# A change to a kernel

A Trainium2 kernel in raw Bass. Each change is traced through the code before it is run; then its result is given, and at the end why.

## The inputs

From the reference program:

~~~python
kernel_name = 'mk_gnn_ffn_d2_gnn_r8_2027c5'
~~~

The reference program's inputs, by name, type and shape:

~~~text
x: float32 [1250, 512]
src: int32 [41250]
dst: int32 [41250]
L0_gnn_wc: float32 [512, 512]
L0_gnn_wn: float32 [512, 512]
L0_gnn_bias: float32 [512]
L0_ffn_ln_g: float32 [512]
L0_ffn_ln_b: float32 [512]
L0_ffn_Wq: float32 [512, 512]
L0_ffn_Wk: float32 [512, 512]
L0_ffn_Wv: float32 [512, 512]
L0_ffn_Wo: float32 [512, 512]
L0_ffn_qn_g: float32 [64]
L0_ffn_kn_g: float32 [64]
L0_ffn_gate_W: float32 [512, 8]
L0_ffn_gate_b: float32 [8]
L0_ffn_W1: float32 [8, 512, 256]
L0_ffn_b1: float32 [8, 256]
L0_ffn_W2: float32 [8, 256, 512]
L0_ffn_b2: float32 [8, 512]
L1_gnn_W_self: float32 [512, 512]
L1_gnn_W_neigh: float32 [512, 512]
L1_gnn_bias: float32 [512]
L1_gnn_gamma: float32 [512]
L1_gnn_beta: float32 [512]
L1_ffn_pos_w: float32 [512, 1, 3]
L1_ffn_pos_b: float32 [512]
L1_ffn_qkv_w: float32 [1536, 512]
L1_ffn_qkv_b: float32 [1536]
L1_ffn_wo_w: float32 [512, 512]
L1_ffn_wo_b: float32 [512]
~~~

## The kernel

This version passes the check below. Parts that the changes do not touch are left out, as marked.

~~~python
from contextlib import ExitStack
import concourse.bass as bass
from concourse import mybir
F32 = mybir.dt.float32
F16 = mybir.dt.float16
F32R = mybir.dt.float32r
I32 = mybir.dt.int32
ALU = mybir.AluOpType
ACT = mybir.ActivationFunctionType
AX_X = mybir.AxisListType.X
P = 128
N = 1250
NT = (N + P - 1) // P
NP = NT * P
TAIL = N - (NT - 1) * P
D = 512
KD = D // P
H = 8
DH = D // H
HP = H // 2
# ... lines 21 to 27 stand in the diff
EX = 8
FF = 256
FB = EX * FF // P
EPS = 1e-5
L2_EPS = 1e-12
MASKED = -1e30
TAKEN = -3e38
CH = 320
NCH = NP // CH
BANK = 512
def pieces(n, most=BANK):
    return [(a, min(most, n - a)) for a in range(0, n, most)]
class Stage:
    def __init__(self, nc, m, ctx, name):
        m.stages += 1
        self.nc, self.ctx, self.name = nc, ctx, f"{name}{m.stages}"
    def signals(self, names):
        return [self.ctx.enter_context(self.nc.semaphore(f"{self.name}_{n}")) for n in names.split()]
    def sb(self, name, shape, dt=F32):
        return self.ctx.enter_context(self.nc.sbuf_tensor(f"{self.name}_{name}", shape, dt))
    def psum(self, name, shape):
        return self.ctx.enter_context(self.nc.psum_tensor(f"{self.name}_{name}", shape, F32))
def load_consts(nc, m, io):
    with ExitStack() as ctx:
        s = Stage(nc, m, ctx, "ld")
        (s_zeroed, s_nodes, s_made, s_small) = s.signals(
            "zeroed nodes made small")
        ruler_i = s.sb("ruler_i", [P, NP], I32)
        block = ctx.enter_context(nc.Block())
        @block.sync
        def _(sp):
            x = io["x"]
            sp.wait_ge(s_zeroed, 1)
            sp.dma_start(m.X[0:TAIL, NT - 1, :], x[(NT - 1) * P:N, :]).then_inc(s_nodes, 16)
            for a in (0, 3, 6):
                sp.dma_start(m.X[:, a:a + 3, :], x[a * P:(a + 3) * P, :].rearrange("(t p) d -> p t d", p=P)
                             ).then_inc(s_nodes, 16)
            sp.wait_ge(s_nodes, 64)
        @block.scalar
        def _(act):
            for vec, name in ((m.bias0, "L0_gnn_bias"), (m.bias1, "L1_gnn_bias"), (m.gamma1, "L1_gnn_gamma"),
                              (m.beta1, "L1_gnn_beta"), (m.wo_b, "L1_ffn_wo_b")):
                act.dma_start(vec[:, :], io[name].rearrange("(a d) -> a d", a=1).broadcast_to([P, D])
                              ).then_inc(s_small, 16)
            act.dma_start(m.v_b[:, :], io["L1_ffn_qkv_b"][2 * D:3 * D].rearrange("(a d) -> a d", a=1)
                          .broadcast_to([P, D])).then_inc(s_small, 16)
            act.wait_ge(s_small, 96)
        @block.gpsimd
        def _(pool):
            pool.memset(m.identf[:, :], 0.0).then_inc(s_made, 1)
            pool.memset(m.causal[:, :], 0.0).then_inc(s_made, 1)
            pool.memset(m.padded[:, :], 0.0).then_inc(s_made, 1)
# ... lines 80 to 88 stand in the diff
                               base=0, pattern=[[-1, P]], channel_multiplier=1).then_inc(s_made, 1)
# ... lines 90 to 101 stand in the diff
                if t == 0:
                    dve.wait_ge(s_nodes, 64)
                dve.bn_stats(m.stats[:, t, :], m.X[:, t, :])
def norm_scales(nc, m, twice=False):
    with ExitStack() as ctx:
        s = Stage(nc, m, ctx, "ns")
        (s_step, s_root) = s.signals(
            "step root")
        tmp = s.sb("tmp", [P, 3, NT])
        block = ctx.enter_context(nc.Block())
        @block.scalar
        def _(act):
            act.wait_ge(s_step, NT)
            act.activation(tmp[:, 0, :], m.mv[:, :, 1], ACT.Sqrt, bias=m.eps[:, 0:1]).then_inc(s_root, 1)
            if twice:
                act.wait_ge(s_step, NT + 3)
                act.activation(tmp[:, 2, :], tmp[:, 1, :], ACT.Sqrt, bias=m.eps[:, 0:1]).then_inc(s_root, 1)
        @block.vector
        def _(dve):
            for t in range(NT):
                dve.bn_aggr(m.mv[:, t, :], m.stats[:, t, :]).then_inc(s_step, 1)
            dve.wait_ge(s_root, 1)
            dve.reciprocal(m.scale[:, :], tmp[:, 0, :]).then_inc(s_step, 1)
            n = NT + 1
            dve.wait_ge(s_step, n)
            if twice:
                dve.tensor_tensor(tmp[:, 1, :], m.mv[:, :, 1], m.scale[:, :], ALU.mult).then_inc(s_step, 1)
                dve.wait_ge(s_step, n + 1)
                dve.tensor_tensor(tmp[:, 1, :], tmp[:, 1, :], m.scale[:, :], ALU.mult).then_inc(s_step, 1)
                dve.wait_ge(s_root, 2)
                dve.reciprocal(tmp[:, 2, :], tmp[:, 2, :]).then_inc(s_step, 1)
                dve.wait_ge(s_step, n + 3)
                dve.tensor_tensor(m.scale[:, :], m.scale[:, :], tmp[:, 2, :], ALU.mult).then_inc(s_step, 1)
# ... lines 135 to 138 left out
def count_edges(nc, m, io, ahead):
    with ExitStack() as ctx:
        s = Stage(nc, m, ctx, "ce")
        (s_blank, s_edges, s_cast, s_turned, s_cols, s_onehot, s_used, s_closed, s_drained, s_flipped,
         s_kept, s_tiles, s_plan, s_lined, s_row, s_far) = s.signals(
            "blank edges cast turned cols onehot used closed drained flipped kept tiles plan lined row far")
# ... lines 145 to 162 left out
        block = ctx.enter_context(nc.Block())
# ... lines 164 to 168 left out
        def _(sp):
            sp.wait_ge(s_blank, 1)
            for n, name in enumerate(("src", "dst")):
                e = io[name]
                for g in range(EG):
                    rows = min(P, full - g * P)
# ... lines 175 to 182 left out
        def _(pool):
            pool.iota(tile_i[:, :], [[P, EG]], base=0, channel_multiplier=1).then_inc(s_tiles, 1)
        @block.vector
        def _(dve):
# ... lines 187 to 207 left out
            tiles = tile_f[:, :].unsqueeze(1).broadcast_to([P, NT, EG])
# ... lines 209 to 294 left out
        def _(act):
            for opened in (s_drained, s_kept):
                act.sem_inc(opened, 1)
            with act.Fori(0, NT) as j:
                act.wait_ge(s_closed, j + 1)
                act.activation(m.A[:, bass.ds(j, 1), :], ps_a[:, 0:NP], ACT.Copy,
                               accum_out=m.deg_d[:, bass.ds(j, 1)]).then_inc(s_drained, 1)
            with act.Fori(0, NT) as j:
                act.wait_ge(s_flipped, j + 1)
                act.activation(m.AT[:, bass.ds(j, 1), :], ps_a[:, 0:NP], ACT.Copy,
                               accum_out=m.deg_s[:, bass.ds(j, 1)]).then_inc(s_kept, 1)
# ... lines 306 to 308 left out
        (s_rows, s_high) = s.signals(
            "rows high")
        block = ctx.enter_context(nc.Block())
        @block.scalar
        def _(act):
            for t in range(NT):
                act.activation(xn[:, t, :], m.X[:, t, :], ACT.Identity, bias=m.shift[:, t:t + 1],
                               scale=m.scale[:, t:t + 1]).then_inc(s_rows, 1)
        @block.vector
        def _(dve):
            for t in range(NT):
                dve.wait_ge(s_rows, t + 1)
                dve.tensor_copy(hi[:, t, :], xn[:, t, :]).then_inc(s_high, 1)
        @block.gpsimd
        def _(pool):
            for t in range(NT):
                pool.wait_ge(s_high, t + 1)
                pool.tensor_tensor(lo[:, t, :], xn[:, t, :], hi[:, t, :], ALU.subtract)
# ... lines 327 to 332 left out
        block = ctx.enter_context(nc.Block())
        @block.tensor
        def _(pe):
            with pe.Fori(0, NCH) as c:
                for f in range(KD):
                    pe.wait_ge(s_kept_a if f % 2 else s_kept_v, 2 * c + 1)
                    for t in range(NT):
                        for part in (hi, lo):
                            mm = pe.matmul(ps[:, f, 0:CH], part[:, t, f * P:(f + 1) * P],
                                           adj[:, t, bass.ts(c, CH)],
                                           start=(t == 0 and part is hi), stop=(t == NT - 1 and part is lo))
                    mm.then_inc(s_summed, 1)
        @block.vector
        def _(dve):
            for opened in (s_kept_v,):
                dve.sem_inc(opened, 1)
            with dve.Fori(0, NCH) as c:
                for f in (0, 2):
                    dve.wait_ge(s_summed, KD * c + f + 1)
                    dve.tensor_copy(agg[:, f, bass.ts(c, CH)], ps[:, f, 0:CH]).then_inc(s_kept_v, 1)
        @block.scalar
        def _(act):
            for opened in (s_kept_a,):
                act.sem_inc(opened, 1)
            with act.Fori(0, NCH) as c:
                for f in (1, 3):
                    act.wait_ge(s_summed, KD * c + f + 1)
                    act.copy(agg[:, f, bass.ts(c, CH)], ps[:, f, 0:CH]).then_inc(s_kept_a, 1)
def graph_rows(nc, m, xn, agg, w_own, w_near, deg, bias, affine=None):
    with ExitStack() as ctx:
# ... lines 363 to 373 left out
        inv = s.sb("inv", [P, NT])
        ps_t = s.psum("ps_t", [P, 2, KD, P])
        ps_n = s.psum("ps_n", [P, 2, BANK])
        ps_o = s.psum("ps_o", [P, 2, BANK])
        block = ctx.enter_context(nc.Block())
        @block.gpsimd
        def _(pool):
            with pool.Fori(0, NT // 2) as i:
                for u in range(2):
                    pool.wait_ge(s_free_t, 2 * i + 1)
                    pool.tensor_copy(xs[:, u, :], xn[:, bass.ds(2 * i + u, 1), :]).then_inc(s_rows_in, 1)
        @block.scalar
        def _(act):
            with act.Fori(0, NT // 2) as i:
                for u in range(2):
                    t = 2 * i + u
                    act.wait_ge(s_near_done, 2 * i + 1)
                    act.copy(near[:, u, :, :], agg[:, :, bass.ts(t, P)]).then_inc(s_near_in, 1)
                    if affine:
                        act.wait_ge(s_step, 9 * t + 4)
                        act.activation(sc[:, u, 0:1], mv[:, u, 1:2], ACT.Sqrt, bias=m.eps[:, 0:1]
                                       ).then_inc(s_root, 1)
# ... lines 396 to 419 left out
        def _(dve):
# ... lines 421 to 432 left out
            with dve.Fori(0, NT // 2) as i:
                for u in range(2):
                    t = 2 * i + u
                    hs, x_t = hsum[:, u, :], m.X[:, bass.ds(t, 1), :]
# ... lines 437 to 467 left out
        (s_turned, s_kept) = s.signals(
            "turned kept")
        ps = s.psum("ps", [P, 2, KD, P])
        block = ctx.enter_context(nc.Block())
        work = [(raw, out, b) for raw, out in zip(raws, outs) for b in range(raw.shape[1])]
        @block.tensor
        def _(pe):
            for n, (raw, out, b) in enumerate(work):
                if n >= 2:
                    pe.wait_ge(s_kept, n - 1)
                for k in range(KD):
                    mm = pe.transpose(ps[:, n % 2, k, :], raw[:, b, k * P:(k + 1) * P], m.identf[:, :])
                mm.then_inc(s_turned, 1)
        @block.vector
        def _(dve):
            for n, (raw, out, b) in enumerate(work):
                dve.wait_ge(s_turned, n + 1)
                dve.tensor_copy(out[:, :, b * P:(b + 1) * P], ps[:, n % 2, :, :]).then_inc(s_kept, 1)
def causal_qkv(nc, m, io, QO, KT, V):
    with ExitStack() as ctx:
# ... lines 488 to 501 left out
        ps_t = s.psum("ps_t", [P, 2, KD, P])
# ... lines 503 to 505 left out
        block = ctx.enter_context(nc.Block())
# ... lines 507 to 518 left out
        def _(act):
# ... lines 520 to 523 left out
            with act.Fori(0, NT // 2) as i:
                for u in range(2):
                    t = 2 * i + u
                    act.wait_ge(s_turned, 2 * i + 1)
                    act.activation(hn[:, u, :], m.X[:, bass.ds(t, 1), :], ACT.Identity,
                                   bias=m.shift[:, bass.ds(t, 1)], scale=m.scale[:, bass.ds(t, 1)]
# ... lines 530 to 546 left out
        def _(dve):
# ... lines 548 to 552 left out
            with dve.Fori(0, NT // 2) as i:
                for u in range(2):
# ... lines 555 to 557 left out
                    for k in range(KD):
                        ins = dve.tensor_scalar(ht[:, u, k, :], ps_t[:, u, k, :], gains[:, k:k + 1],
# ... lines 560 to 577 left out
        def _(pool):
            pool.memset(V[:, :, :].rearrange("p t (h c) -> p (t h) c", h=H)[:, :, DH:DH + 1], 1.0)
# ... lines 580 to 607 left out
def attention(nc, m, QO, KT, V, top, ahead=None):
# ... lines 609 to 613 left out
    before = [0]
# ... lines 615 to 617 left out
    with ExitStack() as ctx:
# ... lines 619 to 638 left out
        ps_t = s.psum("ps_t", [P, BANK])
        ps_o = s.psum("ps_o", [P, BANK])
        block = ctx.enter_context(nc.Block())
# ... lines 642 to 668 left out
        def _(pool):
# ... lines 670 to 688 left out
            def subtract(i, n):
# ... lines 690 to 708 left out
        def _(pe):
# ... lines 710 to 722 left out
            def turn(i, n, g):
# ... lines 724 to 761 left out
        def _(act):
            for opened in (s_exp, s_kept) + ((s_rest,) if top else ()):
                act.sem_inc(opened, 1)
            def exponentials(i, n):
                width = place(n)[2] if not top else N
                act.wait_ge(s_maxed, SN * i + n + 1)
                if top:
                    act.wait_ge(s_read, SN * i + n + 2)
                act.wait_ge(s_turned, GN * i + before[max(n - 1, 0)] + 1)
                act.activation(ex[:, n % 2, 0:width], ps_s[n % 2][:, 0:width], ACT.Exp,
                               bias=negm[:, n % 2:n % 2 + 1]).then_inc(s_exp, 1)
# ... lines 773 to 777 left out
            def keep(i, n):
                for g, (a, w) in enumerate(place(n)[3]):
                    act.wait_ge(s_turned, GN * i + before[n] + g + 2)
                    if g == 0:
                        act.wait_ge(s_o_done, SN * i + max(n - 1, 0) + 1)
                    act.copy(pt[:, n % 2, a:a + w], ps_t[:, 0:w]).then_inc(s_kept, 1)
# ... lines 784 to 799 left out
        def _(dve):
            for opened in (s_o_kept,) + ((s_topped, s_read) if top else ()):
                dve.sem_inc(opened, 1)
            def largest(i, n):
# ... lines 804 to 806 left out
                logits = ps_s[n % 2]
                dve.wait_ge(s_scored, count + 2)
                if not top:
                    own = logits[:, t * P:(t + 1) * P]
                    dve.tensor_tensor(own, own, m.causal[:, :], ALU.add).then_inc(s_masked, 1)
                    dve.wait_ge(s_masked, count + 1)
                    dve.wait_ge(s_exp, SN * i + max(n - 1, 0) + 1)
                    dve.tensor_reduce(nm, logits[:, 0:width], AX_X, ALU.max, negate=True).then_inc(s_maxed, 1)
                    return
                dve.sem_inc(s_passed, 1)
                dve.max(m8[:, 0, :], logits[:, 0:N]).then_inc(s_masked, 1)
                dve.wait_ge(s_masked, 2 * count + 1)
                dve.wait_ge(s_rest, SN * i + max(n - 1, 0) + 1)
                dve.tensor_scalar(nm, m8[:, 0, 0:1], -1.0, None, ALU.mult).then_inc(s_maxed, 1)
                dve.wait_ge(s_probs, SN * i + max(n - 1, 0) + 1)
                dve.sem_inc(s_passed, 1)
                dve.match_replace(left[:, n % 2, :], m8[:, 0, :], logits[:, 0:N], TAKEN).then_inc(s_read, 1)
# ... lines 824 to 826 left out
                dve.sem_inc(s_passed, 1)
                dve.max(m8[:, 1, :], left[:, n % 2, :]).then_inc(s_masked, 1)
                dve.wait_ge(s_masked, 2 * count + 2)
                dve.sem_inc(s_passed, 1)
                dve.match_replace(left[:, n % 2, :], m8[:, 1, :], left[:, n % 2, :], TAKEN).then_inc(s_topped, 1)
            def divide(i, n):
# ... lines 833 to 835 left out
                    for h in range(2):
                        dve.wait_ge(s_fetched[h], 64 * i + 64)
                dve.wait_ge(s_o_kept, SN * i + max(n - 1, 0) + 1)
                dve.reciprocal(rsum[:, n % 2:n % 2 + 1], ps_o[:, DH:DH + 1]).then_inc(s_step, 1)
                dve.wait_ge(s_step, SN * i + n + 1)
                dve.tensor_scalar(QO[:, bass.ds(i, 1), t * P + half * DH:t * P + (half + 1) * DH],
                                  ps_o[:, 0:DH], rsum[:, n % 2:n % 2 + 1], None, ALU.mult).then_inc(s_o_kept, 1)
            ahead = 2
            def pair(i, last):
                for n in range(SN):
                    if not last or n + ahead < SN:
                        largest(i, n + ahead)
                    divide(i, n)
# ... lines 849 to 1006 stand in the diff
        (s_small, s_rows, s_turned, s_cols, s_edge, s_mid, s_step) = s.signals(
            "small rows turned cols edge mid step")
        z = s.sb("z", [P, KD, NP + 2])
        zn = s.sb("zn", [P, 2, D])
        taps = s.sb("taps", [P, KD, 4])
        ps_t = s.psum("ps_t", [P, 2, KD, P])
        block = ctx.enter_context(nc.Block())
        @block.sync
        def _(sp):
            sp.dma_start(taps[:, :, 0:3], io["L1_ffn_pos_w"].rearrange("(k p) a c -> p k (a c)", p=P)
                         ).then_inc(s_small, 16)
            sp.dma_start(taps[:, :, 3:4], io["L1_ffn_pos_b"].rearrange("(k p a) -> p k a", p=P, a=1)
                         ).then_inc(s_small, 16)
            sp.wait_ge(s_small, 32)
        @block.tensor
        def _(pe):
            for opened in (s_turned,):
                pe.sem_inc(opened, 1)
            with pe.Fori(0, NT // 2) as i:
                for u in range(2):
                    pe.wait_ge(s_rows, 2 * i + u + 1)
                    pe.wait_ge(s_cols, 2 * i + 1)
                    for k in range(KD):
                        mm = pe.transpose(ps_t[:, u, k, :], zn[:, u, k * P:(k + 1) * P], m.identf[:, :])
                    mm.then_inc(s_turned, 1)
        @block.scalar
        def _(act):
            with act.Fori(0, NT // 2) as i:
                for u in range(2):
                    t = 2 * i + u
                    act.wait_ge(s_turned, 2 * i + 1)
                    act.activation(zn[:, u, :], m.X[:, bass.ds(t, 1), :], ACT.Identity,
                                   bias=m.shift[:, bass.ds(t, 1)], scale=m.scale[:, bass.ds(t, 1)]
                                   ).then_inc(s_rows, 1)
            act.wait_ge(s_small, 32)
            act.wait_ge(s_edge, 2)
            for k in range(KD):
                act.activation(ct[:, k, :], z[:, k, 1:NP + 1], ACT.Identity, scale=taps[:, k, 1:2],
                               bias=taps[:, k, 3:4]).then_inc(s_mid, 1)
        @block.vector
        def _(dve):
            for opened in (s_cols,):
                dve.sem_inc(opened, 1)
            with dve.Fori(0, NT // 2) as i:
                for u in range(2):
                    t = 2 * i + u
                    dve.wait_ge(s_turned, t + 2)
# ... lines 1054 to 1069 left out
        (s_small, s_projected, s_kept, s_cut, s_v_ps, s_v_kept) = s.signals(
            "small projected kept cut v_ps v_kept")
# ... lines 1072 to 1075 left out
        block = ctx.enter_context(nc.Block())
        scale = float(D) ** -0.5
        @block.sync
        def _(sp):
            sp.dma_start(qb[:, :], io["L1_ffn_qkv_b"][0:2 * D].rearrange("(k p) -> p k", p=P)).then_inc(s_small, 16)
            sp.wait_ge(s_small, 16)
        @block.gpsimd
        def _(pool):
            pool.memset(V[:, :, :].rearrange("p t (h c) -> p (t h) c", h=H)[:, :, DH:DH + 1], 1.0)
# ... lines 1085 to 1105 left out
        def _(act):
            with act.Fori(0, NT // 2) as i:
                for u in range(2):
                    t = 2 * i + u
                    act.wait_ge(s_v_ps, 2 * i + 1)
                    act.copy(cs[:, u, :, :], ct[:, :, bass.ts(t, P)]).then_inc(s_cut, 1)
# ... lines 1112 to 1130 left out
def project_out(nc, m, QO, wo, out):
    with ExitStack() as ctx:
        s = Stage(nc, m, ctx, "po")
        (s_rows, s_turned, s_cols, s_ps, s_step, s_final, s_stored) = s.signals(
            "rows turned cols ps step final stored")
        os_ = s.sb("os_", [P, 2, KD, P])
        ot = s.sb("ot", [P, 2, KD, P])
        ps_t = s.psum("ps_t", [P, 2, KD, P])
        ps_x = s.psum("ps_x", [P, 2, BANK])
        block = ctx.enter_context(nc.Block())
        @block.gpsimd
        def _(pool):
            with pool.Fori(0, NT // 2) as i:
                for u in range(2):
                    pool.wait_ge(s_turned, 2 * i + 1)
                    pool.tensor_copy(os_[:, u, :, :], QO[:, :, bass.ts(2 * i + u, P)]).then_inc(s_rows, 1)
        @block.tensor
        def _(pe):
            for opened in (s_turned, s_ps):
                pe.sem_inc(opened, 1)
            with pe.Fori(0, NT // 2) as i:
                for u in range(2):
# ... lines 1153 to 1158 left out
                    pe.wait_ge(s_cols, t + 2)
# ... lines 1160 to 1164 left out
        def _(dve):
            for opened in (s_cols, s_final):
                dve.sem_inc(opened, 1)
            with dve.Fori(0, NT // 2) as i:
                for u in range(2):
                    t = 2 * i + u
                    x_t = m.X[:, bass.ds(t, 1), :]
                    dve.wait_ge(s_turned, t + 2)
                    dve.wait_ge(s_ps, 2 * i + 1)
                    dve.tensor_copy(ot[:, u, :, :], ps_t[:, u, :, :]).then_inc(s_cols, 1)
                    dve.tensor_tensor(x_t, x_t, m.wo_b[:, :].unsqueeze(1), ALU.add).then_inc(s_step, 1)
                    dve.wait_ge(s_step, t + 1)
                    dve.wait_ge(s_ps, t + 2)
                    dve.tensor_tensor(x_t, x_t, ps_x[:, u:u + 1, :], ALU.add).then_inc(s_final, 1)
        @block.sync
        def _(sp):
            for t in range(NT):
                rows = P if t < NT - 1 else TAIL
                sp.wait_ge(s_final, t + 2)
                sp.dma_start(out[t * P:t * P + rows, :], m.X[0:rows, t, :]).then_inc(s_stored, 16)
            sp.wait_ge(s_stored, 16 * NT)
def load(nc, name, pairs):
    with ExitStack() as ctx:
        done = ctx.enter_context(nc.semaphore(f"{name}_loaded"))
        block = ctx.enter_context(nc.Block())
        @block.sync
        def _(sp):
            for dst, src in pairs:
                sp.dma_start(dst, src).then_inc(done, 16)
            sp.wait_ge(done, 16 * len(pairs))
def rows_of(w):
    return w.rearrange("(k p) n -> p k n", p=P)
class Memory:
    def __init__(self, nc, ctx):
        def sb(name, shape, dt=F32):
            return ctx.enter_context(nc.sbuf_tensor(name, shape, dt))
        self.stages = 0
        self.X = sb("X", [P, NT, D])
        self.AT = sb("AT", [P, NT, NP], F16)
        self.identf = sb("identf", [P, P])
        self.ident16 = sb("ident16", [P, P], F16)
# ... lines 1206 to 1212 stand in the diff
        self.mv = sb("mv", [P, NT, 2])
        self.scale = sb("scale", [P, NT])
        self.shift = sb("shift", [P, NT])
        self.deg_s = sb("deg_s", [P, NT])
        self.deg_d = sb("deg_d", [P, NT])
        self.bias0, self.bias1, self.gamma1, self.beta1, self.wo_b, self.v_b = (
            sb(name, [P, D]) for name in ("bias0", "bias1", "gamma1", "beta1", "wo_b", "v_b"))
def build(nc, io, out):
    with ExitStack() as whole, nc.allow_non_contiguous_dma(reason="vectors of a few hundred elements"):
        m = Memory(nc, whole)
        load_consts(nc, m, io)
        with ExitStack() as ctx:
            m.A = ctx.enter_context(nc.sbuf_tensor("A", [P, NT, NP], F16))
            wc = ctx.enter_context(nc.sbuf_tensor("wc", [P, KD, D], F32))
            wn = ctx.enter_context(nc.sbuf_tensor("wn", [P, KD, D], F32))
            w_in = ctx.enter_context(nc.semaphore("g0_in"))
            count_edges(nc, m, io, (w_in, [(wc[:, :, :], rows_of(io["L0_gnn_wc"])),
                                           (wn[:, :, :], rows_of(io["L0_gnn_wn"]))]))
            graph_layer(nc, m, m.A, m.deg_s, wc, wn, m.bias0)
# ... lines 1232 to 1248 stand in the diff
            wn = ctx.enter_context(nc.sbuf_tensor("wn1", [P, KD, D], F32))
            load(nc, "g1", [(raw[:, 0, :, :], rows_of(io["L1_gnn_W_self"])),
                            (raw[:, 1, :, :], rows_of(io["L1_gnn_W_neigh"]))])
            turn_weights(nc, m, [raw[:, 0, :, :], raw[:, 1, :, :]], [ws, wn])
            graph_layer(nc, m, m.AT, m.deg_d, ws, wn, m.bias1, affine=(m.gamma1, m.beta1))
        with ExitStack() as ctx:
            QO = ctx.enter_context(nc.sbuf_tensor("QO1", [P, KD, NP], F32))
            KT = ctx.enter_context(nc.sbuf_tensor("KT1", [P, KD, NP], F32))
            V = ctx.enter_context(nc.sbuf_tensor("V1", [P, NT, H * (DH + 1)], F32))
            wo = ctx.enter_context(nc.sbuf_tensor("wo1", [P, KD, D], F32))
            norm_scales(nc, m)
            with ExitStack() as pre:
                wt = pre.enter_context(nc.sbuf_tensor("wt", [P, KD, 3 * D], F32))
                with ExitStack() as r:
                    raw = r.enter_context(nc.sbuf_tensor("raw_q", [P, 4 * KD, D], F32))
                    load(nc, "f1", [(raw[:, 0:3 * KD, :], rows_of(io["L1_ffn_qkv_w"])),
                                    (raw[:, 3 * KD:4 * KD, :], rows_of(io["L1_ffn_wo_w"]))])
                    turn_weights(nc, m, [raw[:, 0:3 * KD, :], raw[:, 3 * KD:4 * KD, :]], [wt, wo])
                ct = pre.enter_context(nc.sbuf_tensor("ct", [P, KD, NP], F32))
                conv_cols(nc, m, io, ct)
                top_qkv(nc, m, io, ct, wt, QO, KT, V)
            attention(nc, m, QO, KT, V, top=True)
            project_out(nc, m, QO, wo, out)
def graph_layer(nc, m, adj, deg, w_own, w_near, bias, affine=None):
# ... lines 1273 to 1289 left out
def kernel(**inputs):
# ... lines 1291 to 1294 left out
    arrays, io = {}, {}
    for name in _INS:
        a = np.ascontiguousarray(inputs[name])
        arrays[f"in_{name}"] = a
        io[name] = nc.dram_tensor(f"in_{name}", a.shape, mybir.dt.from_np(a.dtype), kind="ExternalInput").ap()
# ... lines 1300 to 1303 left out
~~~

## The check

Each version is built for the chip and then run in the instruction-level simulator with its race detector on. The run must end, and the outputs must be finite and agree with the reference within bounds. A version can fail by a data race, a semaphore race, a deadlock, NaN or inf, wrong values, a read of memory that it has not written, or a refusal by the build. The simulator fills memory that was never written with NaN and refuses most reads of bytes that still belong to an earlier tile.

## Change 1, to the kernel above

~~~diff
--- before.py
+++ after.py
@@ -21,7 +21,7 @@
 NE = 41250
 ET = (NE + P - 1) // P
 EG = (ET + P - 1) // P
-EARLY = 6
+EARLY = 5
 HOTS = 4
 SPAN = 36
 FAR = 4096
@@ -80,9 +80,8 @@
             pool.memset(m.eps[:, 0:1], EPS).then_inc(s_made, 1)
             pool.memset(m.eps[:, 1:2], L2_EPS).then_inc(s_made, 1)
             pool.memset(m.ones[:, :], 1.0).then_inc(s_made, 1)
-            pool.memset(m.sel[:, :, :], 0.0).then_inc(s_made, 1)
             pool.iota(ruler_i[:, :], [[1, NP]], base=0, channel_multiplier=0).then_inc(s_made, 1)
-            pool.wait_ge(s_made, 8)
+            pool.wait_ge(s_made, 7)
             pool.affine_select(out=m.identf[:, :], in_=m.identf[:, :], compare_op=ALU.not_equal, fill=1.0,
                                base=0, pattern=[[-1, P]], channel_multiplier=1).then_inc(s_made, 1)
             pool.affine_select(out=m.causal[:, :], in_=m.causal[:, :], compare_op=ALU.is_ge, fill=MASKED,
@@ -90,12 +89,10 @@
             pool.affine_select(out=m.padded[:, NT - 1:NT], in_=m.padded[:, NT - 1:NT], compare_op=ALU.is_ge,
                                fill=1.0, base=TAIL - 1, pattern=[[0, 1]], channel_multiplier=-1
                                ).then_inc(s_made, 1)
-            pool.affine_select(out=m.sel[:, :, :], in_=m.sel[:, :, :], compare_op=ALU.not_equal, fill=1.0,
-                               base=0, pattern=[[-1, EX], [0, P]], channel_multiplier=1).then_inc(s_made, 1)
         @block.vector
         def _(dve):
             dve.memset(m.X[:, NT - 1, :], 0.0).then_inc(s_zeroed, 1)
-            dve.wait_ge(s_made, 12)
+            dve.wait_ge(s_made, 10)
             dve.tensor_copy(m.ruler[:, :], ruler_i[:, :])
             dve.tensor_copy(m.ident16[:, :], m.identf[:, :])
             for t in range(NT):
@@ -849,158 +846,259 @@
             for n in range(ahead):
                 largest(0, n)
             each_pair(dve, pair)
-def experts(nc, m, io, QO, w1_first, w1_last, w2):
+def experts(nc, m, io, QO, wo, gw, gb, b1, b2, s_early, early_done, w1_first, w1_last, w2):
+    GROUPS = pieces(N)
+    NG = len(GROUPS)
+    HB, XB, HIDS = 4, 3, 3
+    def tiles(G):
+        a, w = GROUPS[G]
+        return range(a // P, (a + w + P - 1) // P)
+    def rows(t):
+        return P if t < NT - 1 else TAIL
+    h_use, x_use = {}, {}
+    for G in range(NG):
+        if G == 0:
+            for k in range(KD):
+                h_use["turn", 0, k] = len(h_use)
+            for f in range(KD):
+                h_use["own", 0, f] = len(h_use)
+        for e in range(EX):
+            for j in range(2):
+                h_use["w1", G, e, j] = len(h_use)
+            if G + 1 < NG:
+                for k in range(2 * e, 2 * e + 2):
+                    if k < KD:
+                        h_use["turn", G + 1, k] = len(h_use)
+                if 2 <= e < 2 + KD:
+                    h_use["own", G + 1, e - 2] = len(h_use)
+    for G in range(NG):
+        for t in tiles(G):
+            x_use["b2", t] = len(x_use)
+        for e in range(EX):
+            for t in tiles(G):
+                x_use[e, t] = len(x_use)
     with ExitStack() as ctx:
         s = Stage(nc, m, ctx, "ex")
-        (s_small, s_w1, s_w2, s_rows, s_turned, s_cols, s_y_ps, s_y_kept, s_logits, s_expd, s_step, s_gate,
-         s_gate_t, s_gate_row, s_spread, s_hid, s_gelu, s_mixed, s_out, s_added) = s.signals(
-            "small w1 w2 rows turned cols y_ps y_kept logits expd step gate gate_t gate_row "
-            "spread hid gelu mixed out added")
-        wo = s.sb("wo", [P, KD, D])
-        gw = s.sb("gw", [P, KD, EX])
-        gb = s.sb("gb", [1, EX])
-        b1 = s.sb("b1", [P, FB])
-        b2 = s.sb("b2", [EX, D])
-        os_ = s.sb("os_", [P, 2, KD, P])
-        ot = s.sb("ot", [P, 2, KD, P])
-        yt = s.sb("yt", [P, 2, KD, P])
-        hid = s.sb("hid", [P, FB, P])
-        g = s.sb("g", [P, 4, EX])
-        gt = s.sb("gt", [EX, P])
-        ps_t = s.psum("ps_t", [P, KD, P])
-        ps_y = s.psum("ps_y", [P, KD, P])
+        (s_w1, s_w2, s_h_ps, s_h_free, s_logits, s_shifted, s_expd, s_step, s_gate, s_gate_t, s_gate_row,
+         s_x_ps, s_x_free, s_w2_read) = s.signals(
+            "w1 w2 h_ps h_free logits shifted expd step gate gate_t gate_row x_ps x_free w2_read")
+        ot = s.sb("ot", [P, KD, BANK])
+        yt = s.sb("yt", [P, 2, KD, BANK])
+        hid = s.sb("hid", [P, HIDS, 2, BANK])
+        g = s.sb("g", [P, NT, EX])
+        gx = s.sb("gx", [P, 2, 4, EX])
+        gs = s.sb("gs", [P, 3, NT])
+        gt = s.sb("gt", [EX, BANK])
+        ps_h = s.psum("ps_h", [P, HB, BANK])
+        ps_x = s.psum("ps_x", [P, XB, BANK])
         ps_g = s.psum("ps_g", [P, BANK])
-        ps_b = s.psum("ps_b", [P, EX, P])
-        ps_h = s.psum("ps_h", [P, 2, 4, P])
-        ps_x = s.psum("ps_x", [P, BANK])
         block = ctx.enter_context(nc.Block())
-        QB = FB // 4
+        def h_bank(u):
+            return ps_h[:, u % HB, :]
+        def x_bank(v):
+            return ps_x[:, v % XB, :]
         @block.sync
         def _(sp):
-            sp.dma_start(wo[:, :, :], io["L0_ffn_Wo"].rearrange("(k p) n -> p k n", p=P)).then_inc(s_small, 16)
-            sp.dma_start(gw[:, :, :], io["L0_ffn_gate_W"].rearrange("(k p) e -> p k e", p=P)).then_inc(s_small, 16)
-            sp.dma_start(gb[:, :], io["L0_ffn_gate_b"].rearrange("(a e) -> a e", a=1)).then_inc(s_small, 16)
-            sp.dma_start(b1[:, :], io["L0_ffn_b1"].rearrange("e (b p) -> p (e b)", p=P)).then_inc(s_small, 16)
-            sp.dma_start(b2[:, :], io["L0_ffn_b2"]).then_inc(s_small, 16)
             for e in range(EARLY, EX):
                 c = (e - EARLY) * FF
                 sp.dma_start(w1_last[:, :, c:c + FF], rows_of(io["L0_ffn_W1"][e])).then_inc(s_w1, 16)
             w2_rows = io["L0_ffn_W2"].rearrange("e (b p) n -> p (e b) n", p=P)
-            for a in range(0, FB, FB // 2):
-                sp.dma_start(w2[:, a:a + FB // 2, :], w2_rows[:, a:a + FB // 2, :]).then_inc(s_w2, 16)
-            sp.wait_ge(s_small, 80)
-        @block.gpsimd
-        def _(pool):
-            with pool.Fori(0, NT // 2) as i:
-                for u in range(2):
-                    t = 2 * i + u
-                    pool.wait_ge(s_turned, 2 * i + 1)
-                    pool.tensor_copy(os_[:, u, :, :], QO[:, :, bass.ts(t, P)]).then_inc(s_rows, 1)
+            for a in range(0, FB, FB // 4):
+                sp.dma_start(w2[:, a:a + FB // 4, :], w2_rows[:, a:a + FB // 4, :]).then_inc(s_w2, 16)
         @block.tensor
         def _(pe):
-            for opened in (s_turned, s_out, s_y_ps, s_gate_t):
-                pe.sem_inc(opened, 1)
-            pe.wait_ge(s_small, 80)
-            with pe.Fori(0, NT // 2) as i:
-                for u in range(2):
-                    t = 2 * i + u
-                    pe.wait_ge(s_rows, t + 1)
-                    pe.wait_ge(s_cols, t + 1)
+            def open_h(u):
+                if u >= HB:
+                    pe.wait_ge(s_h_free, u - HB + 1)
+            def open_x(v):
+                if v >= XB:
+                    pe.wait_ge(s_x_free, v - XB + 1)
+            def turn(G, k):
+                u = h_use["turn", G, k]
+                open_h(u)
+                for r, t in enumerate(tiles(G)):
+                    mm = pe.transpose(h_bank(u)[:, r * P:(r + 1) * P], QO[:, k, t * P:(t + 1) * P], m.identf[:, :])
+                mm.then_inc(s_h_ps, 1)
+            def own(G, f):
+                u = h_use["own", G, f]
+                a, w = GROUPS[G]
+                open_h(u)
+                pe.wait_ge(s_h_free, h_use["turn", G, KD - 1] + 1)
+                for k in range(KD):
+                    mm = pe.matmul(h_bank(u)[:, 0:w], wo[:, k, f * P:(f + 1) * P], ot[:, k, 0:w],
+                                   start=(k == 0), stop=(k == KD - 1))
+                mm.then_inc(s_h_ps, 1)
+            def logits(G):
+                pe.wait_ge(s_h_free, h_use["own", G, KD - 1] + 1)
+                if G:
+                    pe.wait_ge(s_gate_row, G)
+                for r, t in enumerate(tiles(G)):
+                    to = ps_g[0:rows(t), r * EX:(r + 1) * EX]
                     for k in range(KD):
-                        mm = pe.transpose(ps_t[:, k, :], os_[:, u, k, :], m.identf[:, :])
-                    mm.then_inc(s_turned, 1)
-                    pe.wait_ge(s_cols, t + 2)
-                    pe.wait_ge(s_y_kept, t + 1)
-                    for f in range(KD):
-                        for k in range(KD):
-                            mm = pe.matmul(ps_y[:, f, :], wo[:, k, f * P:(f + 1) * P], ot[:, u, k, :],
-                                           start=(k == 0), stop=(k == KD - 1))
-                    mm.then_inc(s_y_ps, 1)
-                    pe.wait_ge(s_y_kept, t + 2)
-                    pe.wait_ge(s_gate_row, t + 1)
+                        pe.matmul(to, yt[:, G % 2, k, r * P:r * P + rows(t)], gw[:, k, :], start=(k == 0), stop=False)
+                    mm = pe.matmul(to, m.ones[0:1, 0:rows(t)], gb[:, :], start=False, stop=True)
+                mm.then_inc(s_logits, 1)
+            def w1(G, e):
+                a, w = GROUPS[G]
+                pe.wait_ge(s_h_free, h_use["own", G, KD - 1] + 1)
+                for j in range(2):
+                    u = h_use["w1", G, e, j]
+                    open_h(u)
+                    c = (2 * e + j) * P
+                    w1_e = w1_first
+                    if e >= EARLY:
+                        w1_e, c = w1_last, c - EARLY * FF
+                        if G == 0 and j == 0:
+                            pe.wait_ge(s_w1, 16 * (EX - EARLY))
                     for k in range(KD):
-                        pe.matmul(ps_g[:, 0:EX], yt[:, u, k, :], gw[:, k, :], start=(k == 0), stop=False)
-                    pe.matmul(ps_g[:, 0:EX], m.ones[0:1, :], gb[:, :], start=False, stop=True).then_inc(s_logits, 1)
-                    for q in range(QB):
-                        pe.wait_ge(s_gelu, 4 * (QB * t) + 4 * max(q - 1, 0) + 1)
-                        for b in range(4):
-                            f = 4 * q + b
-                            early = f * P < EARLY * FF
-                            w1, c = (w1_first, f * P) if early else (w1_last, f * P - EARLY * FF)
-                            if not early and f * P == EARLY * FF:
-                                pe.wait_ge(s_w1, 16 * (EX - EARLY))
-                            for k in range(KD):
-                                mm = pe.matmul(ps_h[:, q % 2, b, :], w1[:, k, c:c + P], yt[:, u, k, :],
-                                               start=(k == 0), stop=(k == KD - 1))
-                        mm.then_inc(s_hid, 1)
-                    pe.wait_ge(s_gate, t + 1)
-                    pe.transpose(ps_g[0:EX, P:2 * P], g[:, 3, :], m.identf[:, :]).then_inc(s_gate_t, 1)
-                    pe.wait_ge(s_gate_row, t + 2)
-                    for e in range(EX):
-                        mm = pe.matmul(ps_b[:, e, :], m.sel[:, e, :], gt[:, :], start=True, stop=True)
-                    mm.then_inc(s_spread, 1)
-                    pe.wait_ge(s_added, t + 1)
-                    pe.matmul(ps_x[:, :], gt[:, :], b2[:, :], start=True, stop=False)
-                    pe.wait_ge(s_w2, 32)
-                    for q in range(QB):
-                        pe.wait_ge(s_mixed, QB * t + q + 1)
-                        for b in range(4):
-                            f = 4 * q + b
-                            mm = pe.matmul(ps_x[:, :], hid[:, f, :], w2[:, f, :], start=False, stop=(f == FB - 1))
-                    mm.then_inc(s_out, 1)
+                        mm = pe.matmul(h_bank(u)[:, 0:w], w1_e[:, k, c:c + P], yt[:, G % 2, k, 0:w],
+                                       start=(k == 0), stop=(k == KD - 1))
+                    mm.then_inc(s_h_ps, 1)
+            def gate_turn(G):
+                pe.wait_ge(s_gate, G + 1)
+                for r, t in enumerate(tiles(G)):
+                    mm = pe.transpose(ps_g[0:EX, r * P:r * P + rows(t)], g[0:rows(t), t, :],
+                                      m.identf[0:rows(t), 0:rows(t)])
+                mm.then_inc(s_gate_t, 1)
+            def add_b2(G):
+                pe.wait_ge(s_gate_row, G + 1)
+                for r, t in enumerate(tiles(G)):
+                    v = x_use["b2", t]
+                    open_x(v)
+                    pe.matmul(x_bank(v)[0:rows(t), :], gt[:, r * P:r * P + rows(t)], b2[:, :], start=True, stop=True
+                              ).then_inc(s_x_ps, 1)
+            def w2_of(G, e):
+                if G == 0 and e == 0:
+                    pe.wait_ge(s_w2, 64)
+                pe.wait_ge(s_h_free, h_use["w1", G, e, 1] + 1)
+                for r, t in enumerate(tiles(G)):
+                    v = x_use[e, t]
+                    open_x(v)
+                    for j in range(2):
+                        mm = pe.matmul(x_bank(v)[0:rows(t), :], hid[:, (EX * G + e) % HIDS, j, r * P:r * P + rows(t)],
+                                       w2[:, 2 * e + j, :], start=(j == 0), stop=(j == 1))
+                    mm.then_inc(s_x_ps, 1)
+            pe.wait_ge(s_early, early_done)
+            for k in range(KD):
+                turn(0, k)
+            for f in range(KD):
+                own(0, f)
+            logits(0)
+            for G in range(NG):
+                for e in range(EX):
+                    w1(G, e)
+                    if G + 1 < NG:
+                        for k in range(2 * e, 2 * e + 2):
+                            if k < KD:
+                                turn(G + 1, k)
+                        if 2 <= e < 2 + KD:
+                            own(G + 1, e - 2)
+                    if e == 0:
+                        if G:
+                            w2_of(G - 1, EX - 1)
+                        gate_turn(G)
+                    else:
+                        if e == 1:
+                            add_b2(G)
+                        w2_of(G, e - 1)
+                    if e == 6 and G + 1 < NG:
+                        logits(G + 1)
+            w2_of(NG - 1, EX - 1)
         @block.scalar
         def _(act):
-            for opened in (s_y_kept, s_gelu):
-                act.sem_inc(opened, 1)
-            act.wait_ge(s_small, 80)
-            with act.Fori(0, NT // 2) as i:
-                for u in range(2):
-                    t = 2 * i + u
-                    act.wait_ge(s_y_ps, t + 2)
-                    act.copy(yt[:, u, :, :], ps_y[:, :, :]).then_inc(s_y_kept, 1)
-                    act.wait_ge(s_step, 3 * t + 1)
-                    act.activation(g[:, 0, :], ps_g[:, 0:EX], ACT.Exp, bias=g[:, 1, 0:1],
-                                   accum_out=g[:, 1, 1:2]).then_inc(s_expd, 1)
-                    act.wait_ge(s_out, t + 1)
-                    for q in range(QB):
-                        act.wait_ge(s_hid, QB * t + q + 1)
-                        for b in range(4):
-                            f = 4 * q + b
-                            act.activation(hid[:, f, :], ps_h[:, q % 2, b, :], ACT.Gelu_apprx_tanh,
-                                           bias=b1[:, f:f + 1]).then_inc(s_gelu, 1)
+            def keep(G, u, to):
+                w = GROUPS[G][1]
+                act.wait_ge(s_h_ps, u + 1)
+                act.copy(to[:, 0:w], h_bank(u)[:, 0:w]).then_inc(s_h_free, 1)
+            def keep_turned(G, k):
+                keep(G, h_use["turn", G, k], ot[:, k, :])
+            def keep_own(G, f):
+                if G >= 2:
+                    act.wait_ge(s_h_ps, h_use["w1", G - 2, EX - 1, 1] + 1)
+                keep(G, h_use["own", G, f], yt[:, G % 2, f, :])
+            def exponentials(G):
+                nr = len(tiles(G))
+                act.wait_ge(s_shifted, G + 1)
+                act.activation(gx[:, 1, 0:nr, :], gx[:, 0, 0:nr, :], ACT.Exp).then_inc(s_expd, 1)
+            def gelu(G, e):
+                w = GROUPS[G][1]
+                n = EX * G + e
+                if n >= HIDS:
+                    G0, e0 = divmod(n - HIDS, EX)
+                    act.wait_ge(s_x_ps, x_use[e0, tiles(G0)[-1]] + 1)
+                for j in range(2):
+                    u = h_use["w1", G, e, j]
+                    f = 2 * e + j
+                    act.wait_ge(s_h_ps, u + 1)
+                    act.activation(hid[:, n % HIDS, j, 0:w], h_bank(u)[:, 0:w], ACT.Gelu_apprx_tanh,
+                                   bias=b1[:, f:f + 1]).then_inc(s_h_free, 1)
+            act.wait_ge(s_early, early_done)
+            for k in range(KD):
+                keep_turned(0, k)
+            for f in range(KD):
+                keep_own(0, f)
+            exponentials(0)
+            for G in range(NG):
+                for e in range(EX):
+                    gelu(G, e)
+                    if G + 1 < NG:
+                        for k in range(2 * e, 2 * e + 2):
+                            if k < KD:
+                                keep_turned(G + 1, k)
+                        if 2 <= e < 2 + KD:
+                            keep_own(G + 1, e - 2)
+                if G + 1 < NG:
+                    exponentials(G + 1)
         @block.vector
         def _(dve):
-            for opened in (s_cols, s_gate_row, s_added):
-                dve.sem_inc(opened, 1)
-            with dve.Fori(0, NT // 2) as i:
-                for u in range(2):
-                    t = 2 * i + u
-                    dve.wait_ge(s_turned, t + 2)
-                    dve.wait_ge(s_y_ps, 2 * i + 1)
-                    dve.tensor_copy(ot[:, u, :, :], ps_t[:, :, :]).then_inc(s_cols, 1)
-                    dve.wait_ge(s_logits, t + 1)
-                    dve.tensor_reduce(g[:, 1, 0:1], ps_g[:, 0:EX], AX_X, ALU.max, negate=True).then_inc(s_step, 1)
-                    dve.wait_ge(s_expd, t + 1)
-                    dve.reciprocal(g[:, 1, 2:3], g[:, 1, 1:2]).then_inc(s_step, 1)
-                    dve.wait_ge(s_step, 3 * t + 2)
-                    dve.wait_ge(s_gate_t, t + 1)
-                    dve.tensor_scalar(g[:, 3, :], g[:, 0, :], g[:, 1, 2:3], None, ALU.mult).then_inc(s_gate, 1)
-                    dve.wait_ge(s_gate_t, t + 2)
-                    dve.wait_ge(s_out, t + 1)
-                    dve.tensor_copy(gt[:, :], ps_g[0:EX, P:2 * P]).then_inc(s_gate_row, 1)
-                    dve.wait_ge(s_spread, t + 1)
-                    for q in range(QB):
-                        dve.wait_ge(s_gelu, 4 * (QB * t) + 4 * q + 4 + 1)
-                        for e in range(2):
-                            h2 = hid[:, 4 * q + 2 * e:4 * q + 2 * e + 2, :]
-                            ins = dve.tensor_tensor(h2, h2, ps_b[:, 2 * q + e, :].unsqueeze(1).broadcast_to([P, 2, P]),
-                                                    ALU.mult)
-                        ins.then_inc(s_mixed, 1)
-                    dve.wait_ge(s_out, t + 2)
-                    x_t = m.X[:, bass.ds(t, 1), :]
-                    dve.tensor_tensor(x_t, x_t, ps_x[:, :].unsqueeze(1), ALU.add).then_inc(s_added, 1)
-                    dve.wait_ge(s_added, t + 2)
-                    dve.bn_stats(m.stats[:, bass.ds(t, 1), :], x_t).then_inc(s_step, 1)
+            def gates(G):
+                ts = tiles(G)
+                nr, t0 = len(ts), ts[0]
+                top = P if G < NG - 1 else TAIL
+                lg = ps_g[:, 0:nr * EX].rearrange("p (r e) -> p r e", r=nr)
+                most, total, inv = (gs[:, n, t0:t0 + nr] for n in range(3))
+                dve.wait_ge(s_logits, G + 1)
+                dve.tensor_reduce(most, lg, AX_X, ALU.max).then_inc(s_step, 1)
+                dve.wait_ge(s_step, 3 * G + 1)
+                dve.tensor_tensor(gx[:, 0, 0:nr, :], lg, most.unsqueeze(2).broadcast_to([P, nr, EX]), ALU.subtract
+                                  ).then_inc(s_shifted, 1)
+                dve.wait_ge(s_expd, G + 1)
+                dve.tensor_reduce(total, gx[:, 1, 0:nr, :], AX_X, ALU.add).then_inc(s_step, 1)
+                dve.wait_ge(s_step, 3 * G + 2)
+                dve.reciprocal(inv, total).then_inc(s_step, 1)
+                dve.wait_ge(s_step, 3 * G + 3)
+                dve.tensor_tensor(g[:, t0:t0 + nr, :], gx[:, 1, 0:nr, :], inv.unsqueeze(2).broadcast_to([P, nr, EX]),
+                                  ALU.mult).then_inc(s_gate, 1)
+            def gate_rows(G):
+                w = GROUPS[G][1]
+                dve.wait_ge(s_gate_t, G + 1)
+                if G:
+                    dve.wait_ge(s_x_ps, x_use["b2", tiles(G - 1)[-1]] + 1)
+                dve.tensor_copy(gt[:, 0:w], ps_g[0:EX, 0:w]).then_inc(s_gate_row, 1)
+            def add(G, e):
+                for t in tiles(G):
+                    n = rows(t)
+                    x_t = m.X[0:n, t, :]
+                    v = x_use[e, t]
+                    dve.wait_ge(s_x_ps, v + 1)
+                    if e == "b2":
+                        dve.tensor_tensor(x_t, x_t, x_bank(v)[0:n, :], ALU.add).then_inc(s_x_free, 1)
+                    else:
+                        dve.wait_ge(s_x_free, v - len(tiles(G)) + 1)
+                        dve.scalar_tensor_tensor(out=x_t, in0=x_bank(v)[0:n, :], scalar=g[0:n, t, e:e + 1], in1=x_t,
+                                                 op0=ALU.mult, op1=ALU.add).then_inc(s_x_free, 1)
+            for G in range(NG):
+                if G == 0:
+                    gates(0)
+                gate_rows(G)
+                add(G, "b2")
+                for e in range(EX):
+                    add(G, e)
+                    if e == 5 and G + 1 < NG:
+                        gates(G + 1)
+                dve.wait_ge(s_x_free, x_use[EX - 1, tiles(G)[-1]] + 1)
+                for t in tiles(G):
+                    dve.bn_stats(m.stats[:, t, :], m.X[:, t, :])
 def conv_cols(nc, m, io, ct):
     with ExitStack() as ctx:
         s = Stage(nc, m, ctx, "cv")
@@ -1206,7 +1304,6 @@
         self.ruler = sb("ruler", [P, NP], F16)
         self.causal = sb("causal", [P, P])
         self.ones = sb("ones", [P, P])
-        self.sel = sb("sel", [EX, EX, P])
         self.padded = sb("padded", [P, NT])
         self.eps = sb("eps", [P, 2])
         self.stats = sb("stats", [P, NT, 6])
@@ -1232,17 +1329,27 @@
         with ExitStack() as ctx:
             QO = ctx.enter_context(nc.sbuf_tensor("QO", [P, KD, NP], F32))
             w1_first = ctx.enter_context(nc.sbuf_tensor("w1_first", [P, KD, EARLY * FF], F32))
+            wo = ctx.enter_context(nc.sbuf_tensor("wo0", [P, KD, D], F32))
+            gw = ctx.enter_context(nc.sbuf_tensor("gw", [P, KD, EX], F32))
+            gb = ctx.enter_context(nc.sbuf_tensor("gb", [1, EX], F32))
+            b1 = ctx.enter_context(nc.sbuf_tensor("b1", [P, FB], F32))
+            b2 = ctx.enter_context(nc.sbuf_tensor("b2", [EX, D], F32))
             w1_in = ctx.enter_context(nc.semaphore("w1_in"))
+            early = [(wo[:, :, :], rows_of(io["L0_ffn_Wo"])),
+                     (gw[:, :, :], io["L0_ffn_gate_W"].rearrange("(k p) e -> p k e", p=P)),
+                     (gb[:, :], io["L0_ffn_gate_b"].rearrange("(a e) -> a e", a=1)),
+                     (b1[:, :], io["L0_ffn_b1"].rearrange("e (b p) -> p (e b)", p=P)),
+                     (b2[:, :], io["L0_ffn_b2"])]
+            early += [(w1_first[:, :, e * FF:(e + 1) * FF], rows_of(io["L0_ffn_W1"][e])) for e in range(EARLY)]
             with ExitStack() as att:
                 KT = att.enter_context(nc.sbuf_tensor("KT", [P, KD, NP], F32))
                 V = att.enter_context(nc.sbuf_tensor("V", [P, NT, H * (DH + 1)], F32))
                 norm_scales(nc, m, twice=True)
                 causal_qkv(nc, m, io, QO, KT, V)
-                attention(nc, m, QO, KT, V, top=False, ahead=(w1_in, [
-                    (w1_first[:, :, e * FF:(e + 1) * FF], rows_of(io["L0_ffn_W1"][e])) for e in range(EARLY)]))
+                attention(nc, m, QO, KT, V, top=False, ahead=(w1_in, early))
             w1_last = ctx.enter_context(nc.sbuf_tensor("w1_last", [P, KD, (EX - EARLY) * FF], F32))
             w2 = ctx.enter_context(nc.sbuf_tensor("w2", [P, FB, D], F32))
-            experts(nc, m, io, QO, w1_first, w1_last, w2)
+            experts(nc, m, io, QO, wo, gw, gb, b1, b2, w1_in, 16 * len(early), w1_first, w1_last, w2)
         with ExitStack() as ctx:
             raw = ctx.enter_context(nc.sbuf_tensor("raw_g", [P, 2, KD, D], F32))
             ws = ctx.enter_context(nc.sbuf_tensor("ws", [P, KD, D], F32))
~~~

### Trace

1. Hunks in order.
- `EARLY` 6→5: `w1_first` holds 5 experts, `w1_last` 3.
- `load_consts`: the `m.sel` memset and select go; `s_made` waits 8→7 and 12→10.
- `experts`: rewritten over token groups. PSUM `ps_h` 4 banks, `ps_x` 3, `ps_g` 1. New `ot`, `yt`, `hid`, `g`, `gx`, `gs`, `gt`; semaphores `s_h_ps/s_h_free`, `s_x_ps/s_x_free` and the gate chain. The Pool block goes.
- `Memory`: `sel` goes.
- `build`: `wo`, `gw`, `gb`, `b1`, `b2` are allocated outside and loaded through `early` on `w1_in`.

2. `s_made`: increments before the first wait are identf, causal, padded, eps twice, ones, iota = 7. Three selects follow, making 10. Both new constants agree. The printed uses of `m.sel` are all removed.

3. Shapes. `pieces(1250)` gives (0,512), (512,512), (1024,226). Tiles are 0–3, 4–7, 8–9; the last has 98 rows, and 128+98=226 = w. PSUM is 4+3+1 = 8 banks, exactly the memory.

4. SBUF in `experts`. Persistent data comes to about 63,250 bytes (X 20,480, AT 25,600, six vectors 12,288, the rest small). Stage data: QO 20,480, w1_first 20,480, wo 8,192, b2 2,048, w1_last 12,288, w2 32,768, ot 8,192, yt 16,384, hid 12,288, gt 2,048, and about 900 of small ones: about 136,100. The total is about 199,300, against about 208 KiB usable. In the attention stage growth is 8,192+2,272−4,096 for the smaller w1_first −4,096 for sel = 2,272 bytes; its other buffers are left out, so that total cannot be formed.

5. Early loads. `early` has 5+5 = 10 entries, and `early_done` is 160. PE and ACT wait for 160 before touching wo, gw, gb, b1, b2 or w1_first. How `attention` issues the list is left out; it receives the same (semaphore, pairs) form. `w1_last` gets 3 loads, 48, and PE waits `16 * (EX - EARLY)` = 48 at e=5. `w2` gets 4 loads, and PE waits 64. All are full totals, as DMA completion needs.

6. Numbering of `ps_h`. `h_use` gives turn 0–3, own 4–7, w1(0,0) 8–9, turn(1,0..1) 10–11, w1(0,1) 12–13, turn 14–15, w1(0,2) 16–17, own(1,0) 18. PE issues w1, then turns, then own in that order; ACT does gelu, keep_turned, keep_own in the same order. Bank reuse: u=12 waits `s_h_free` 9, which is gelu of u=8, the same bank 0. Closed by `pe.wait_ge(s_h_free, u - HB + 1)`.

7. Can `ot` be overwritten under a reader? keep_turned(1,0), u=10, waits `s_h_ps` 11. PE has then finished own(0,3), count 8; the Trainium skill's tensor-engine page says matmuls complete in program order. `yt[:, 0]` is reused by group 2: keep_own waits for w1(0,7,1), which follows logits(0) and all group-0 w1 reads. Readers of `ot` and `yt` wait for the last copy through `h_use[..., KD - 1] + 1`. Closed.

8. `hid`: n%3 slots. gelu(0,3) waits for the last tile of w2_of(0,0) on `s_x_ps`. w2_of waits for the second gelu of its expert, and in-order ACT covers the first. Columns 0:w are written, and the last read ends at 226 in group 2. Closed.

9. `ps_x`: order is b2 for the group's tiles, then experts 0–7. v=0–3 b2, 4–7 expert 0, and so on. PE emits add_b2(G) at e=1, after w2_of(G−1,7) at e=0, matching DVE. v=3 waits `s_x_free` 1, the same bank as v=0. In `add`, v=4 waits `s_x_free` 1, the b2 add to the same X tile. In group 2, with nr=2, v−2+1 again names the earlier add of that tile. `bn_stats` waits for the last addition. Closed.

10. Gate chain on `ps_g`. logits(G) waits `s_gate_row` ≥ G before overwriting; gate_turn(G) waits `s_gate`, which comes after DVE has read the logits; gate_rows waits `s_gate_t`. So PE writes never meet a DVE read of that bank. `gt` reuse waits for the preceding group's last b2 matmul. `s_step` gets three increments per group: waits 3G+1, 3G+2, 3G+3 fit. `gx[:, 1]` is rewritten by ACT only after the next `s_shifted`, and group G's product had met `s_gate` and PE long before.

11. Does `gates(2)` read unwritten PSUM? `lg` covers 128 partitions, but tile 9 writes 98. Partitions 98–127 of columns 8:16 still hold group 1's logits from tile 5; gate_turn writes partitions 0–7 only. They are finite and belong to the same tensor. Those rows of `g` are never used, since PE and DVE slice `0:rows(t)`. `top` is computed and unused, harmlessly. Each logits group finishes before the next `start` clears bits in the bank, so no partial sum is lost.

12. Deadlock at a group boundary. DVE runs gates(1) after add(0,5). That needs logits(1), issued at e=6 right after w2_of(0,5), and its own copies were kept by ACT at e=5. gates(1) then needs exponentials(1), which follows gelu(0,7). gelu(0,7) needs w1(0,7), issued before w2_of(0,6), and w2_of(0,4), already issued. While w2_of(0,6) tile 3 waits for DVE, ACT and DVE can finish gates(1) without PE. Then add(0,6) frees a bank. No cycle.

13. Start: logits(0) needs own(0,3). ACT waits exponentials(0) before gelu(0,0); DVE supplies `s_shifted` from logits(0). PE meanwhile runs w1(0,0) and turns 10, 11 needing `s_h_free` 7 and 8, both copied before exponentials(0). gate_turn(0) follows. At the end, w2_of(2,7) needs gelu(2,7), which needs w2_of(2,4), issued earlier. Closed.

14. Legality. `scalar_tensor_tensor` has one PSUM input, X in SBUF and a [n,1] scalar, all starting at partition 0; the skill's PSUM page allows one PSUM tensor input. Matmuls have at most 512 fp32 columns in one bank. The transpose of `g[0:98, t, :]` uses a 98×98 identity. `ACT.Exp` without a bias uses the default, where other printed Exp calls pass one; the ScalarE page allows an immediate. Pool no longer touches this stage.

15. Values: Σ g_e·b2_e plus Σ g_e·(gelu·W2_e) is the same sum, with gating moved after W2. Normalization is over 8 experts. QO has tokens on partitions within a tile, so turn gives features by tokens; old `os_` slices were the same. Pad rows of X now skip the addition and stay finite as before, but `bn_stats` still reads full tiles.

16. No fault was found. The riskiest access is the `ps_x` bank reuse among three banks with DVE busy in gates; `pe.wait_ge(s_x_free, v - XB + 1)` closes it. Remaining doubt is the unseen attention-stage space and the `early` handling there. The forecast is a pass.

Verdict before the run: it passes the check (chance of passing: 86 in 100).

### Result

The version passed the check. It also gave the right result on a Trainium2 chip.

## Why change 1 passed

A near version deadlocked:

~~~text
DeadlockException: Deadlock detected!
simulate(): machine quiescent with 18 timeline(s) still parked — deadlock:
  Core 0: DVE waits for an instruction of its own.
  The program has branches, so an instruction said to be still to come may never run.
  Core 0: DVE is stuck at I-5038 (TensorTensor, kernel.py:1063): ex12_step (Sem178) is 4 and must be >= 5. DVE I-5040 (TensorReduce, kernel.py:1066) would add 1, but comes 1 instruction after this wait, on the same engine; 4 more instructions would add to it.
  Core 0: PE is stuck at I-4342 (Matmult, kernel.py:978): ex12_x_free (Sem183) is 28 and must be >= 29. DVE I-5047 (TensorScalarPtr, kernel.py:1088) would ad
~~~

From that version to this one:

~~~diff
--- before.py
+++ after.py
@@ -1060,12 +1060,12 @@
                 dve.wait_ge(s_logits, G + 1)
                 dve.tensor_reduce(most, lg, AX_X, ALU.max).then_inc(s_step, 1)
-                dve.wait_ge(s_step, 4 * G + 1)
+                dve.wait_ge(s_step, 3 * G + 1)
                 dve.tensor_tensor(gx[:, 0, 0:nr, :], lg, most.unsqueeze(2).broadcast_to([P, nr, EX]), ALU.subtract
                                   ).then_inc(s_shifted, 1)
                 dve.wait_ge(s_expd, G + 1)
                 dve.tensor_reduce(total, gx[:, 1, 0:nr, :], AX_X, ALU.add).then_inc(s_step, 1)
-                dve.wait_ge(s_step, 4 * G + 2)
+                dve.wait_ge(s_step, 3 * G + 2)
                 dve.reciprocal(inv, total).then_inc(s_step, 1)
-                dve.wait_ge(s_step, 4 * G + 3)
+                dve.wait_ge(s_step, 3 * G + 3)
                 dve.tensor_tensor(g[:, t0:t0 + nr, :], gx[:, 1, 0:nr, :], inv.unsqueeze(2).broadcast_to([P, nr, EX]),
                                   ALU.mult).then_inc(s_gate, 1)
~~~

The place where the near version broke is the softmax chain in `gates(G)`, where DVE waits on its own counter. Per group, `s_step` is incremented by the `most` reduce, the `total` reduce and the reciprocal: three, because the subtract signals `s_shifted` and the final product signals `s_gate`. The absolute waits must therefore step by three, as in `dve.wait_ge(s_step, 3 * G + 1)` and its two followers.

The near version used `4 * G`. Group 0 passes, since both give 1, 2, 3. In group 1 the first reduce brings the count to 3 + 1 = 4, but the wait asks for 5, exactly what the message reports. The fifth increment is the `total` TensorReduce, behind that wait on the same engine.

PE then stops because group 0 has freed 4 + 6·4 = 28 banks by `add(0, 5)`, and v=31 needs `s_x_free` 29, which only `add(0, 6)` after `gates(1)` supplies.

The rule comes from the code's own counts and the message: a wait must not need an increment placed after it on its own engine. With `3 * G`, ACT and DVE can finish `gates(1)` while PE is parked on v=31.

The trace in hindsight. The forecast was right. Step 10 decided it: "three increments per group: waits 3G+1, 3G+2, 3G+3 fit". Step 12 also holds: w2_of(0,6) takes v=28 to 31, its tile 3 needs `s_x_free` 29, and `gates(1)` needs nothing behind that matmul; the near run parked PE at 28 against 29. Steps 4 and 5 left open the attention-stage space and the `early` handling in unprinted lines, and step 14 assumed a default bias for `ACT.Exp`; the passing simulation and chip run settle these for this build. Step 16 ranked the `ps_x` reuse as riskiest; no printed run shows that failing.

To carry over. When a rewritten stage uses absolute semaphore targets per group, count the instructions that increment that semaphore in one group and check the second group's targets, because group 0 hides a wrong multiplier.
